# A change to a kernel

A Trainium2 kernel in raw Bass for eight cores. Each change is traced through the code before it is run; then its result is given, and at the end why.

## The inputs

From the reference program:

~~~python
kernel_name = 'mk_decoder_postln_d1_seqx_r8_7a4528'
~~~

The reference program's inputs, by name, type and shape, before any split over the cores:

~~~text
x: float32 [4, 256, 512]
ctx_4096: float32 [4, 1601, 512]
L0_attn_wq: float32 [512, 6144]
L0_attn_wkv: float32 [512, 8256]
L0_attn_wo: float32 [4096, 512]
L0_xattn_Wq: float32 [512, 512]
L0_xattn_bq: float32 [512]
L0_xattn_Wk: float32 [512, 512]
L0_xattn_bk: float32 [512]
L0_ffn_w_gate: float32 [256, 512]
L0_ffn_s_wgate: float32 [256]
L0_ffn_w_up: float32 [256, 512]
L0_ffn_s_wup: float32 [256]
L0_ffn_w_down: float32 [512, 256]
L0_ffn_s_wdown: float32 [512]
L0_ffn_inv_gate: float32 [512]
L0_ffn_inv_up: float32 [512]
L0_ffn_inv_inter: float32 [256]
~~~

## The kernel

This version passes the check below. Parts that the changes do not touch are left out, as marked.

~~~python
from contextlib import ExitStack
import concourse.bass as bass
from concourse import mybir
ALU = mybir.AluOpType
ACT = mybir.ActivationFunctionType
F32 = mybir.dt.float32
F32R = mybir.dt.float32r
BF16 = mybir.dt.bfloat16
AX_X = mybir.AxisListType.X
CORES = 8
P = 128
B, S, D = 4, 256, 512
HALVES = CORES // B
ROWS = S // HALVES
DC = D // P
H, DH = 32, 128
PAIRS = H // 2
DQ = 192
SCALE = DQ ** -0.5
NEG = -1e30
CTX = 1601
KEY_TILES = -(-CTX // P)
KEYS = KEY_TILES * P
CHUNKS = 4
TILES_OF = [KEY_TILES // CHUNKS] * (CHUNKS - 1) + [KEY_TILES - (CHUNKS - 1) * (KEY_TILES // CHUNKS)]
FIRST_TILE = [sum(TILES_OF[:j]) for j in range(CHUNKS)]
CHUNK_AT = [P * t for t in FIRST_TILE]
VALID = [P * t for t in TILES_OF[:-1]] + [CTX - CHUNK_AT[-1]]
WIDTHS = [w + w % 2 for w in VALID]
XSCALE = D ** -0.5
FI = 256
QMAX = 127.0
MAGIC = 12582912.0
LIMIT = 10.0
EPS = 1e-5
PIECE = 1024
RAW = 8
CTX_FIRST = 3
CTX_PIECES = -(-DC * sum(WIDTHS) // PIECE)
ROW_PIECES = (KEY_TILES + 1) // 2
def stream_order():
    by_turn = [[("k", 0), ("q", 0), ("v", 0)]]
    for p in range(PAIRS):
        now = [(m, p + 1) for m in "qkv"] if p + 1 < PAIRS else [("rows", j) for j in range(3)]
        now.append(("o", p))
        if CTX_FIRST <= p < CTX_FIRST + CTX_PIECES:
            now.append(("cols", p - CTX_FIRST))
        by_turn.append(now)
    last = [("rows", j) for j in range(3, ROW_PIECES)] + [("xq", 0), ("xq", 1), ("xk", 0), ("xk", 1)]
    return by_turn, last + [("ffn", j) for j in range(3)]
BY_TURN, LAST = stream_order()
ORDER = [k for now in BY_TURN for k in now] + LAST
INDEX = {k: n for n, k in enumerate(ORDER)}
def whole(k):
    return k in (("k", 0), ("q", 0), ("xq", 0), ("xq", 1), ("xk", 0), ("xk", 1))
def high_engine(k):
    return None if whole(k) else "dve" if k[0] == "cols" else "act"
def low_engine(k):
    return None if whole(k) else "pool" if k[0] in ("o", "cols") else "dve"
def count_on(engine_of, k):
    return sum(engine_of(j) == engine_of(k) for j in ORDER[:INDEX[k] + 1])
def width(k):
    if k == ("cols", CTX_PIECES - 1):
        return DC * sum(WIDTHS) - PIECE * (CTX_PIECES - 1)
    return D if k == ("rows", ROW_PIECES - 1) else PIECE
class Chain:
    def __init__(self, engine, semaphore):
        self.engine, self.semaphore, self.n = engine, semaphore, 0
    def step(self, ins):
        self.n += 1
        ins.then_inc(self.semaphore, 1)
    def settle(self):
        self.engine.wait_ge(self.semaphore, self.n)
def build(nc, x_cols, x_rows, mask_in, w_stream, ctx_cols, ctx_rows, xa_bq, xa_bk, ffn_rows, ident_in, out):
    ctx = ExitStack()
    with ctx:
        def sb(name, shape, dt):
            return ctx.enter_context(nc.sbuf_tensor(name, shape, dt))
        def sem(name):
            return ctx.enter_context(nc.semaphore(name))
# ... lines 81 to 97 left out
        x1 = sb("x1", [P, D], F32)
        x2 = sb("x2", [P, D], F32)
        xs = sb("xs", [P, KEYS], F32)
        rows = sb("rows", [P, 4 * D + FI], F32)
        qp = sb("qp", [P, 2, DC, P], F32R)
        qit = sb("qit", [P, 2, P], F32R)
        small = sb("small", [P, 128], F32)
        zeros = sb("zeros", [P, 512], BF16)
        nbias = small[:, 0:4]
        rsum = small[:, 4:8]
# ... lines 108 to 141 left out
        bank = [ctx.enter_context(nc.psum_tensor(f"bank{i}", [P, 512], F32)) for i in range(8)]
# ... lines 143 to 145 left out
        last_pv_bank = [pv_bank, v_bank]
        q_bank = [bank[7], bank[3], bank[1], bank[2]]
        x1t_bank = [bank[5], bank[6]]
        qp_bank = [bank[4], bank[6], bank[5], bank[0]]
# ... lines 150 to 152 left out
        xp_bank = [bank[3], bank[4]]
        gate_t_bank, up_t_bank = [bank[1], bank[6]], [bank[2], bank[0]]
        gu_bank, dn_bank = [bank[4], bank[3]], [bank[7], bank[2]]
        idle_bank = bank[5]
        landed = [sem(f"landed{i}") for i in range(RAW)]
        consts_in = sem("consts_in")
# ... lines 159 to 164 left out
        zeros_set = sem("zeros_set")
# ... lines 166 to 171 left out
        x_lo = sem("x_lo")
        ffn_rows_in = sem("ffn_rows_in")
        hi_done = {"act": sem("hi_by_act"), "dve": sem("hi_by_dve")}
        lo_done = {"dve": sem("lo_by_dve"), "pool": sem("lo_by_pool")}
# ... lines 176 to 192 left out
        o_mm = sem("o_mm")
        step = sem("step")
        x1_done = sem("x1_done")
        x1t_mm = sem("x1t_mm")
# ... lines 197 to 200 left out
        qp_mm = sem("qp_mm")
        qp_hi = sem("qp_hi")
# ... lines 203 to 217 left out
        quant_gate = sem("quant_gate")
        quant_up = sem("quant_up")
        gate_t_mm = sem("gate_t_mm")
        up_t_mm = sem("up_t_mm")
        gate_out = sem("gate_out")
        up_out = sem("up_out")
# ... lines 224 to 231 left out
        def source(k):
            if k[0] == "cols":
                return ctx_cols[k[1]][:, 0:width(k)]
            if k[0] == "rows":
                return ctx_rows[k[1]][:, 0:width(k)]
            if k[0] in "qkvo":
                return w_stream[4 * k[1] + "qkvo".index(k[0])]
            return w_stream[4 * PAIRS + {"xq": 0, "xk": 2, "ffn": 4}[k[0]] + k[1]]
        Q_SLOT, K_SLOT, V_SLOT, O_SLOT = 0, 2, 4, 6
        ROWS_IN = [(K_SLOT, (qk_mm, 2 * PAIRS - 2)), (V_SLOT, (v_mm, PAIRS - 1)), (Q_SLOT, (q_mm, PAIRS - 1)),
                   (K_SLOT + 1, (qk_mm, 2 * PAIRS)), (V_SLOT + 1, (v_mm, PAIRS)), (Q_SLOT + 1, (q_mm, PAIRS)),
                   (O_SLOT, (o_mm, PAIRS - 1))]
        def w_slot(k):
            return ROWS_IN[k[1]][0] if k[0] == "rows" else {"q": Q_SLOT, "k": K_SLOT, "v": V_SLOT, "o": O_SLOT}[k[0]] + k[1] % 2
        def parts(k):
            if k[0] in ("cols", "ffn"):
                a, w = PIECE * k[1], width(k)
                return cols_hi[:, a:a + w], cols_lo[:, a:a + w]
            return tuple(w[:, w_slot(k), 0:width(k)] for w in (w_hi, w_lo))
        def raw_of(k):
            return raw[:, INDEX[k] % RAW, 0:width(k)]
        def free(k):
            if k[0] == "rows":
                return ROWS_IN[k[1]][1]
            if k[0] == "ffn":
                last_column = PIECE * (k[1] + 1) - 1
                return xs_mm, sum(DC * at <= last_column for at in CHUNK_AT)
            if k[0] == "cols" or k[1] < 2:
                return None
            return {"q": (q_mm, k[1] - 1), "k": (qk_mm, 2 * (k[1] - 1)), "v": (v_mm, k[1] - 1), "o": (o_mm, k[1] - 1)}[k[0]]
        def raw_free(k):
            if k == ("k", 0):
                return qk_mm, 2
            if k == ("v", 0):
                return v_mm, 1
            if whole(k):
                return {"q": (q_mm, 1), "xq": (xq_mm, DC), "xk": (qp_mm, DC)}[k[0]]
            return low_count(k)
        def landing(k):
            n = INDEX[k]
            return landed[n % RAW], 16 * (n // RAW + 1)
        def high_count(k):
            return hi_done[high_engine(k)], count_on(high_engine, k)
        def low_count(k):
            return lo_done[low_engine(k)], count_on(low_engine, k)
        block = ctx.enter_context(nc.Block())
        @block.sync
        def _(sp):
# ... lines 280 to 285 left out
            for n, k in enumerate(ORDER):
# ... lines 287 to 294 left out
                if n == INDEX[("o", PAIRS // 2)]:
                    sp.dma_start(rows[:, :], ffn_rows).then_inc(ffn_rows_in, 16)
                    sp.dma_start(bq, xa_bq).then_inc(consts_in, 16)
                    sp.dma_start(bk, xa_bk).then_inc(consts_in, 16)
# ... lines 299 to 307 left out
        def _(pool):
            def low(k):
                hi, lo = parts(k)
                pool.wait_ge(*high_count(k))
                pool.tensor_tensor(lo, raw_of(k), hi.bitcast(F32), ALU.subtract).then_inc(lo_done["pool"], 1)
# ... lines 313 to 316 left out
            def deviation(n):
                pool.wait_ge(var_done, n)
                pool.tensor_tensor(rstd, var, minus_half, ALU.pow).then_inc(rstd_done, 1)
            pool.wait_ge(half_set, 1)
            deviation(1)
            deviation(2)
            pool.wait_ge(ffn_rows_in, 16)
            pool.wait_ge(xb_cast, 1)
            pool.tensor_tensor(xq[:, 1, :], x_bf, inv_x[:, 1, :], ALU.mult).then_inc(smooth, 1)
            deviation(3)
        @block.scalar
        def _(act):
            def high(k):
                act.wait_ge(*(landing(k) if k[0] != "ffn" else (ffn_scaled, k[1] + 1)))
                if free(k):
                    act.wait_ge(*free(k))
                nc.scalar.copy(parts(k)[0], raw_of(k)).then_inc(hi_done["act"], 1)
            def exp_scores(p):
                for h in range(2):
                    c = 2 * (p % 2) + h
                    act.wait_ge(masked, 2 * p + h + 1)
                    nc.scalar.activation(prob[:, h, :], s_bank[h][:, 0:S], ACT.Exp, bias=nbias[:, c:c + 1],
                                         scale=-1.0, accum_out=rsum[:, c:c + 1]).then_inc(exped, 1)
            def qk_high(p, h):
                act.wait_ge(qk_mm, 2 * p + h + 1)
                nc.scalar.copy(qkt[:, 0, h, :], qk_bank[h][:, 0:3 * P]).then_inc(qk_hi, 1)
            def q_copy(p):
                act.wait_ge(q_mm, p + 1)
                nc.scalar.copy(q_rows[:, :], v_bank[:, 0:S]).then_inc(q_out, 1)
            def v_copy(p):
                act.wait_ge(v_mm, p + 1)
                nc.scalar.copy(v[:, p % 2, :], (v_bank if p > 0 else v0_bank)[:, :]).then_inc(v_out, 1)
            def pt_copy(p):
                act.wait_ge(t_mm, p + 1)
                nc.scalar.copy(pt[:, :], t_bank[:, :]).then_inc(pt_out, 1)
            def at_high(p):
                act.wait_ge(pv_mm, p + 1)
                nc.scalar.copy(at[:, 0, :], pv_bank[:, 0:2 * P]).then_inc(at_hi, 1)
            def at_high_last(h):
                act.wait_ge(pv_mm, PAIRS + h)
                nc.scalar.copy(at[:, 0, h * P:(h + 1) * P], last_pv_bank[h][:, 0:P]).then_inc(at_hi, 1)
# ... lines 358 to 363 left out
            nc.scalar.copy(xt[:, 0, half:PIECE], x_f[:, half:PIECE]).then_inc(x_hi, 1)
            high(("v", 0))
            q_copy(0)
            for p in range(PAIRS):
# ... lines 368 to 371 left out
                if p == 1:
                    high(("o", 0))
                if p == 0:
                    high(mine[0])
                    qk_high(p, 0)
                    qk_high(p, 1)
                    high(mine[1])
                    v_copy(p)
                    high(mine[2])
                    continue
                high(mine[0])
                high(mine[1])
                qk_high(p, 0)
                high(mine[2])
                qk_high(p, 1)
                pt_copy(p - 1)
                high(mine[3])
                if p + 1 < PAIRS:
                    v_copy(p)
                    at_high(p - 1)
                else:
                    at_high(p - 1)
                    exp_scores(p)
                    v_copy(p)
            pt_copy(PAIRS - 1)
            at_high_last(0)
            at_high_last(1)
            for j in range(3, ROW_PIECES):
                high(("rows", j))
            for j in range(2):
                act.wait_ge(x1t_mm, j + 1)
                nc.scalar.copy(x1t[:, 2 * j:2 * j + 2, :].rearrange("p c t -> p (c t)"), x1t_bank[j][:, 0:S])\
                    .then_inc(x1t_out, 1)
            act.wait_ge(consts_in, 32)
            for c in range(DC):
                act.wait_ge(xq_mm, c + 1)
                nc.scalar.activation(qt[:, c, :], q_bank[c][:, 0:P], ACT.Identity, bias=bq[:, c:c + 1])\
                    .then_inc(xq_out, 1)
            for c in range(DC):
                act.wait_ge(qp_mm, c + 1)
                nc.scalar.copy(qp[:, 0, c, :], qp_bank[c][:, 0:P]).then_inc(qp_hi, 1)
            act.wait_ge(pad_set, 1)
            def exp_context(j):
                g = j // 2
                act.wait_ge(xb_done, g + 1)
                nc.scalar.activation(xs[:, CHUNK_AT[j]:CHUNK_AT[j] + VALID[j]], xs_bank[j][:, 0:VALID[j]], ACT.Exp,
                                     bias=xbias[:, g:g + 1], scale=XSCALE,
                                     accum_out=xsums[:, j:j + 1]).then_inc(x_exp, 1)
            def xp_high(j):
                act.wait_ge(xt_mm, j + 1)
                if j >= 2:
                    act.wait_ge(xpv_mm, j - 1)
                w = TILES_OF[j] * P
                nc.scalar.copy(ptx[:, j % 2, 0, 0:w], xp_bank[j % 2][:, 0:w]).then_inc(xp_hi, 1)
            high(("ffn", 0))
            high(("ffn", 1))
            exp_context(0)
            exp_context(1)
            xp_high(0)
            high(("ffn", 2))
            xp_high(1)
            exp_context(2)
            exp_context(3)
            act.wait_ge(gneg_done, 1)
            nc.scalar.activation(gw, gneg, ACT.Exp).then_inc(gw_done, 1)
            xp_high(2)
            xp_high(3)
            act.wait_ge(magic_set, 1)
            nc.scalar.activation(warm[:, 1:2], warm[:, 0:1], ACT.Silu)
            act.wait_ge(scale_done, 1)
            for j in range(2):
                half = xq[:, 0, j * S:(j + 1) * S]
                nc.scalar.activation(half, half, ACT.Identity, bias=magic, scale=qsc[:, 1:2]).then_inc(quant_gate, 1)
            for j in range(2):
                act.wait_ge(gate_t_mm, j + 1)
                nc.scalar.activation(qt8[:, 0, 2 * j:2 * j + 2, :].rearrange("p c t -> p (c t)"),
                                     gate_t_bank[j][:, 0:S], ACT.Identity, bias=neg_magic).then_inc(gate_out, 1)
            act.wait_ge(gu_mm, 1)
            nc.scalar.activation(silu, gu_bank[0][:, 0:FI], ACT.Silu, scale=qsc[:, 0:1]).then_inc(silu_done, 1)
            act.wait_ge(qi_mm, 1)
            nc.scalar.activation(qit[:, :, :].rearrange("p c t -> p (c t)"), t_bank[:, 0:2 * P], ACT.Identity,
                                 bias=neg_magic).then_inc(qi_out, 1)
        @block.vector
        def _(dve):
            ch = Chain(dve, step)
            def high(k):
                dve.wait_ge(*landing(k))
                if free(k):
                    dve.wait_ge(*free(k))
                nc.vector.tensor_copy(parts(k)[0], raw_of(k)).then_inc(hi_done["dve"], 1)
            def low(k):
                hi, lo = parts(k)
                dve.wait_ge(*high_count(k))
                nc.vector.tensor_tensor(lo, raw_of(k), hi.bitcast(F32), ALU.subtract).then_inc(lo_done["dve"], 1)
            def mask_scores(p):
                for h in range(2):
                    c = 2 * (p % 2) + h
                    dve.wait_ge(s_mm, 2 * p + h + 1)
                    sc = s_bank[h][:, 0:S]
                    nc.vector.tensor_tensor_reduce(sc, sc, mask[:, :], -SCALE, 3.0e38, ALU.add, ALU.min,
                                                   nbias[:, c:c + 1]).then_inc(masked, 1)
            def normalise(p):
                for h in range(2):
                    c = 2 * (p % 2) + h
                    dve.wait_ge(exped, 2 * p + h + 1)
                    nc.vector.reciprocal(rinv[:, c:c + 1], rsum[:, c:c + 1]).then_inc(inverted, 1)
                    dve.wait_ge(inverted, 2 * p + h + 1)
                    nc.vector.tensor_scalar(prob[:, h, :], prob[:, h, :], rinv[:, c:c + 1], None, ALU.mult)\
                        .then_inc(normed, 1)
            def qk_low(p, h):
                dve.wait_ge(qk_hi, 2 * p + h + 1)
                nc.vector.tensor_tensor(qkt[:, 1, h, :], qk_bank[h][:, 0:3 * P], qkt[:, 0, h, :].bitcast(F32),
                                        ALU.subtract).then_inc(qk_lo, 1)
            def at_low(p):
                dve.wait_ge(at_hi, p + 1)
                nc.vector.tensor_tensor(at[:, 1, :], pv_bank[:, 0:2 * P], at[:, 0, :].bitcast(F32),
                                        ALU.subtract).then_inc(at_lo, 1)
            nc.vector.memset(zeros[:, :], 0.0).then_inc(zeros_set, 1)
            nc.vector.memset(warm, 0.0).then_inc(warm_set, 1)
            nc.vector.memset(minus_half, -0.5).then_inc(half_set, 1)
# ... lines 492 to 501 left out
            for p in range(PAIRS):
# ... lines 503 to 509 left out
                    qk_low(p, 0)
                    qk_low(p, 1)
                    low(mine[1])
                    mask_scores(p)
                    low(mine[2])
                    continue
                low(mine[0])
                low(mine[1])
                qk_low(p, 0)
                low(mine[2])
                qk_low(p, 1)
                for k in BY_TURN[p + 1]:
                    if high_engine(k) == "dve":
                        high(k)
                at_low(p - 1)
            mask_scores(PAIRS - 1)
            normalise(PAIRS - 1)
            for h in range(2):
                dve.wait_ge(at_hi, PAIRS + h)
                nc.vector.tensor_tensor(at[:, 1, h * P:(h + 1) * P], last_pv_bank[h][:, 0:P],
                                        at[:, 0, h * P:(h + 1) * P].bitcast(F32), ALU.subtract).then_inc(at_lo, 1)
            norms = [0]
            def scaled(dst, src):
                return nc.vector.tensor_scalar(dst, src, mv[:, 0:1], rstd, ALU.subtract, ALU.mult)
            def part_stats(j, src):
                ch.settle()
                ch.step(nc.vector.bn_stats(stats[:, 6 * j:6 * j + 6], src))
            def moments(n_parts):
                ch.settle()
                ch.step(nc.vector.bn_aggr(mv, stats[:, 0:6 * n_parts]))
                ch.settle()
                nc.vector.tensor_scalar(var, mv[:, 1:2], EPS, None, ALU.add).then_inc(var_done, 1)
                norms[0] += 1
                dve.wait_ge(rstd_done, norms[0])
            HALF_ROW = [slice(j * D // 2, (j + 1) * D // 2) for j in range(2)]
            dve.wait_ge(o_mm, PAIRS)
            part_stats(0, o_bank[:, :])
            moments(1)
            for half in HALF_ROW:
                scaled(x1[:, half], o_bank[:, half]).then_inc(x1_done, 1)
            def scale_ffn(j):
                k = ("ffn", j)
                dve.wait_ge(*landing(k))
                w = raw_of(k).rearrange("p (c d) -> p c d", c=PIECE // s_ffn[j].shape[-1])
                nc.vector.tensor_tensor(w, w, s_ffn[j].unsqueeze(1).to_broadcast(w.shape), ALU.mult)\
                    .then_inc(ffn_scaled, 1)
            for j in range(3, ROW_PIECES):
                low(("rows", j))
            dve.wait_ge(ffn_rows_in, 16)
            scale_ffn(0)
            scale_ffn(1)
            for c in range(DC):
                dve.wait_ge(qp_hi, c + 1)
                nc.vector.tensor_tensor(qp[:, 1, c, :], qp_bank[c][:, 0:P], qp[:, 0, c, :].bitcast(F32),
                                        ALU.subtract).then_inc(qp_lo, 1)
            dve.wait_ge(cb_mm, 1)
            ch.step(nc.vector.tensor_scalar(cb, cb_bank[:, 0:1], XSCALE, None, ALU.mult))
            scale_ffn(2)
            def chunk_max(j):
                dve.wait_ge(xs_mm, j + 1)
                ch.step(nc.vector.reduce_max(mx[:, j:j + 1], xs_bank[j][:, 0:VALID[j]], AX_X))
            def group_bias(g):
                ch.settle()
                ch.step(nc.vector.reduce_max(gmax[:, g:g + 1], mx[:, 2 * g:2 * g + 2], AX_X))
                ch.settle()
                ch.step(nc.vector.tensor_scalar(gmax[:, g:g + 1], gmax[:, g:g + 1], XSCALE, cb, ALU.mult, ALU.add))
                ch.settle()
                nc.vector.tensor_tensor(xbias[:, g:g + 1], cb, gmax[:, g:g + 1], ALU.subtract).then_inc(xb_done, 1)
            def xp_low(j):
                dve.wait_ge(xp_hi, j + 1)
                w = TILES_OF[j] * P
                nc.vector.tensor_tensor(ptx[:, j % 2, 1, 0:w], xp_bank[j % 2][:, 0:w],
                                        ptx[:, j % 2, 0, 0:w].bitcast(F32), ALU.subtract).then_inc(xp_lo, 1)
            chunk_max(0)
            chunk_max(1)
            group_bias(0)
            low(("ffn", 0))
            chunk_max(2)
            xp_low(0)
            low(("ffn", 1))
            chunk_max(3)
            group_bias(1)
            xp_low(1)
            dve.wait_ge(xb_done, 2)
            ch.settle()
            ch.step(nc.vector.reduce_max(xtop, gmax, AX_X))
            ch.settle()
            nc.vector.tensor_scalar(gneg, gmax, xtop, None, ALU.subtract).then_inc(gneg_done, 1)
            low(("ffn", 2))
            xp_low(2)
            xp_low(3)
            dve.wait_ge(x_exp, CHUNKS)
            for g in range(2):
                ch.step(nc.vector.reduce_sum(gsum[:, g:g + 1], xsums[:, 2 * g:2 * g + 2], AX_X))
            ch.settle()
            dve.wait_ge(gw_done, 1)
            ch.step(nc.vector.tensor_tensor(gsum, gsum, gw, ALU.mult))
            ch.settle()
            ch.step(nc.vector.reduce_sum(xsum, gsum, AX_X))
            ch.settle()
            ch.step(nc.vector.reciprocal(xinv, xsum))
            ch.settle()
            ch.step(nc.vector.tensor_scalar(gw, gw, xinv, None, ALU.mult))
            ch.settle()
            dve.wait_ge(xpv_mm, 2)
            ch.step(nc.vector.scalar_tensor_tensor(x2[:, :], early_bank[:, :], gw[:, 0:1], x1[:, :], ALU.mult, ALU.add))
            ch.settle()
            for j, half in enumerate(HALF_ROW):
                dve.wait_ge(xpv_mm, 5 + j)
                ch.step(nc.vector.scalar_tensor_tensor(x2[:, half], late_bank[j][:, 0:D // 2], gw[:, 1:2], x2[:, half],
                                                       ALU.mult, ALU.add))
                part_stats(j, x2[:, half])
            moments(2)
            scaled(x_bf, x2[:, :]).then_inc(xb_cast, 1)
            dve.wait_ge(xb_cast, 1)
            dve.wait_ge(ffn_rows_in, 16)
            ch.step(nc.vector.tensor_tensor(xq[:, 0, :], x_bf, inv_x[:, 0, :], ALU.mult))
            def scale_of(x_, k):
                scale, recip, amax = qsc[:, 2 * k:2 * k + 1], qsc[:, 2 * k + 1:2 * k + 2], qsc[:, 6 + k:7 + k]
                ch.settle()
                ch.step(nc.vector.tensor_reduce(amax, x_, AX_X, ALU.max, apply_absolute_value=True))
                ch.settle()
                ch.step(nc.vector.tensor_scalar(scale, amax, 1.0 / QMAX, 1e-8, ALU.mult, ALU.max))
                ch.settle()
                return nc.vector.reciprocal(recip, scale)
            def quantise(x_, k):
                return nc.vector.tensor_scalar(x_, x_, qsc[:, 2 * k + 1:2 * k + 2], MAGIC, ALU.mult, ALU.add)
            scale_of(xq[:, 0, :], 0).then_inc(scale_done, 1)
            dve.wait_ge(smooth, 1)
            ch.step(scale_of(xq[:, 1, :], 1))
            ch.settle()
            for half in HALF_ROW:
                quantise(xq[:, 1, half], 1).then_inc(quant_up, 1)
            for j in range(2):
                dve.wait_ge(up_t_mm, j + 1)
                nc.vector.tensor_scalar(qt8[:, 1, 2 * j:2 * j + 2, :].rearrange("p c t -> p (c t)"),
                                        up_t_bank[j][:, 0:S], -MAGIC, None, ALU.add).then_inc(up_out, 1)
            ch.step(scaled(x2[:, :], x2[:, :]))
            dve.wait_ge(gu_mm, 2)
            dve.wait_ge(silu_done, 1)
            ch.step(nc.vector.scalar_tensor_tensor(silu, gu_bank[1][:, 0:FI], qsc[:, 2:3], silu, ALU.mult, ALU.mult))
            ch.settle()
            ch.step(nc.vector.tensor_scalar(in_bf, silu, LIMIT, -LIMIT, ALU.min, ALU.max))
            ch.settle()
            ch.step(nc.vector.tensor_tensor(in_xs, in_bf, inv_i, ALU.mult))
            ch.settle()
            ch.step(scale_of(in_xs, 2))
            ch.settle()
            quantise(in_xs, 2).then_inc(qi_done, 1)
            for j, half in enumerate(HALF_ROW):
                dve.wait_ge(dn_mm, j + 1)
                ch.step(nc.vector.scalar_tensor_tensor(y[:, half], dn_bank[j][:, 0:D // 2], qsc[:, 4:5], x2[:, half],
                                                       ALU.mult, ALU.add))
                part_stats(j, y[:, half])
            moments(2)
            for half in HALF_ROW:
                scaled(y[:, half], y[:, half]).then_inc(y_done, 1)
        @block.tensor
        def _(pe):
            def three(out_, lhs, rhs, steps, start=True, stop=True):
                n, k = 3 * len(steps), 0
                for st in steps:
                    for a, b in ((0, 0), (0, 1), (1, 0)):
                        ins = nc.tensor.matmul(out_, lhs(a, st), rhs(b, st), start=start and k == 0,
                                               stop=stop and k == n - 1)
                        k += 1
                return ins
            def exact(out_, lhs, rhs, steps):
                for st in steps:
                    ins = nc.tensor.matmul(out_, lhs(st), rhs(st), start=st == 0, stop=st == len(steps) - 1)
                return ins
            def keep_clock(n):
                for _ in range(n):
                    nc.tensor.matmul(idle_bank[:, :], zeros[:, 0:P], zeros[:, :], start=True, stop=True)
            w_parts = (w_hi, w_lo)
            def q_project(p):
                slot = w_slot(("q", p))
                pe.wait_ge(*low_count(("q", p)))
                if p > 1:
                    pe.wait_ge(v_out, p)
                three(v_bank[:, 0:S], lambda a, c: xt4[:, a, c, P:2 * P],
                      lambda b, c: w_parts[b][:, slot, c * S:(c + 1) * S], range(DC)).then_inc(q_mm, 1)
            def k_project(p, h):
                slot = w_slot(("k", p))
                pe.wait_ge(qk_lo, 2 * (p - 1) + h + 1)
                pe.wait_ge(*low_count(("k", p)))
                three(qk_bank[h][:, P:3 * P], lambda a, c: w_parts[a][:, slot, h * D + c * P:h * D + (c + 1) * P],
                      lambda b, c: xt4[:, b, c, :], range(DC))
                if h == 0:
                    pe.wait_ge(q_out, p + 1)
                transpose_q(h)
            def transpose_q(h):
                nc.tensor.transpose(qk_bank[h][:, 0:P], q_rows[:, h * P:(h + 1) * P], ident[:, :]).then_inc(qk_mm, 1)
            def first_pair():
                k_raw, q_raw, v_raw = (raw_of((m, 0)) for m in "kqv")
                for h in range(2):
                    for c in range(DC):
                        if h == 0 and c == 0:
                            pe.wait_ge(x_front_in, 16)
                            pe.wait_ge(first_k_in, 16)
                        if h == 0 and c == 2:
                            pe.wait_ge(x_back_in, 16)
                        if h == 1 and c == 0:
                            keep_clock(2)
                            pe.wait_ge(*landing(("k", 0)))
                        a = h * D + c * P
                        nc.tensor.matmul(qk_bank[h][:, P:3 * P], k_raw[:, a:a + P], x_f4[:, c, :],
                                         start=c == 0, stop=c == DC - 1)
                keep_clock(2)
                pe.wait_ge(*landing(("q", 0)))
                exact(v_bank[:, 0:S], lambda c: x_f4[:, c, P:2 * P], lambda c: q_raw[:, c * S:(c + 1) * S],
                      range(DC)).then_inc(q_mm, 1)
                pe.wait_ge(*landing(("v", 0)))
                exact(v0_bank[:, 0:S], lambda c: x_f4[:, c, 0:P], lambda c: v_raw[:, c * S:(c + 1) * S], range(DC))
                pe.wait_ge(q_out, 1)
                pe.wait_ge(ident_set, 16)
                transpose_q(0)
                transpose_q(1)
                pe.wait_ge(x_lo, 2)
                pe.wait_ge(*low_count(("v", 0)))
                slot = w_slot(("v", 0))
                three(v0_bank[:, S:2 * S], lambda a, c: xt4[:, a, c, P:2 * P],
                      lambda b, c: w_parts[b][:, slot, c * S:(c + 1) * S], range(DC)).then_inc(v_mm, 1)
                scores(0)
            def v_project(p, r):
                slot = w_slot(("v", p))
                if r == 0:
                    pe.wait_ge(*low_count(("v", p)))
                    pe.wait_ge(v_out, p)
                ins = three(v_bank[:, r * S:(r + 1) * S], lambda a, c: xt4[:, a, c, r * P:(r + 1) * P],
                            lambda b, c: w_parts[b][:, slot, c * S:(c + 1) * S], range(DC))
                if r == 1:
                    ins.then_inc(v_mm, 1)
            def scores(p):
                for h in range(2):
                    pe.wait_ge(qk_lo, 2 * p + h + 1)
                    if p > 0:
                        pe.wait_ge(exped, 2 * (p - 1) + h + 1)
                    three(s_bank[h][:, 0:S], lambda a, _: qkt[:, a, h, 0:P], lambda b, _: qkt[:, b, h, P:3 * P],
                          [0]).then_inc(s_mm, 1)
            def transpose_p(p):
                if p > 0:
                    pe.wait_ge(pt_out, p)
                for h in range(2):
                    pe.wait_ge(normed, 2 * p + h + 1)
                    for r in range(2):
                        ins = nc.tensor.transpose(t_bank[:, (2 * h + r) * P:(2 * h + r + 1) * P],
                                                  prob[:, h, r * P:(r + 1) * P], ident[:, :])
                ins.then_inc(t_mm, 1)
            def attend_head(p, h, out_):
                return exact(out_, lambda r: v[:, p % 2, r * S + h * P:r * S + (h + 1) * P],
                             lambda r: pt[:, (2 * h + r) * P:(2 * h + r + 1) * P], range(2))
            def attend(p):
                pe.wait_ge(v_out, p + 1)
                pe.wait_ge(pt_out, p + 1)
                if p > 0:
                    pe.wait_ge(at_lo, p)
                for h in range(2):
                    ins = attend_head(p, h, pv_bank[:, h * P:(h + 1) * P])
                ins.then_inc(pv_mm, 1)
            def output_head(p, h, stop=False):
                slot = w_slot(("o", p))
                if h == 0:
                    pe.wait_ge(*low_count(("o", p)))
                    pe.wait_ge(at_lo, p + 1)
                return three(o_bank[:, :], lambda a, _: at[:, a, h * P:(h + 1) * P],
                             lambda b, _: w_parts[b][:, slot, h * D:(h + 1) * D], [0], start=False, stop=stop)
            def output(p):
                output_head(p, 0)
                output_head(p, 1).then_inc(o_mm, 1)
            def output_last():
                slot = w_slot(("o", PAIRS - 1))
                pe.wait_ge(*low_count(("o", PAIRS - 1)))
                for h in range(2):
                    for part, (a, b) in enumerate(((0, 0), (0, 1), (1, 0))):
                        if part != 1:
                            pe.wait_ge((at_hi, at_lo)[a], PAIRS + h)
                        ins = nc.tensor.matmul(o_bank[:, :], at[:, a, h * P:(h + 1) * P],
                                               w_parts[b][:, slot, h * D:(h + 1) * D], start=False,
                                               stop=h == 1 and part == 2)
                ins.then_inc(o_mm, 1)
            pe.wait_ge(zeros_set, 1)
            keep_clock(9)
            first_pair()
            for p in range(1, PAIRS):
                q_project(p)
                if p == 2:
                    pe.wait_ge(own_in, 16)
                    nc.tensor.matmul(o_bank[:, :], ident[:, :], x_own[:, :], start=True, stop=False)
                if p > 1:
                    output(p - 2)
                k_project(p, 0)
                k_project(p, 1)
                if p > 1:
                    transpose_p(p - 1)
                v_project(p, 0)
                if p == 1:
                    transpose_p(0)
                if p + 1 == PAIRS:
                    attend(p - 1)
                    scores(p)
                v_project(p, 1)
                if p < PAIRS - 1:
                    attend(p - 1)
                if p + 1 < PAIRS:
                    scores(p)
            output_head(PAIRS - 2, 0)
            transpose_p(PAIRS - 1)
            output_head(PAIRS - 2, 1).then_inc(o_mm, 1)
            pe.wait_ge(v_out, PAIRS)
            pe.wait_ge(pt_out, PAIRS)
            for h in range(2):
                attend_head(PAIRS - 1, h, last_pv_bank[h][:, 0:P]).then_inc(pv_mm, 1)
            output_last()
            keep_clock(8)
            for j in range(2):
                pe.wait_ge(x1_done, j + 1)
                for i in range(2):
                    c = 2 * j + i
                    ins = nc.tensor.transpose(x1t_bank[j][:, i * P:(i + 1) * P], x1[:, c * P:(c + 1) * P], ident[:, :])
                ins.then_inc(x1t_mm, 1)
            def by_halves(banks, name, operand, ready, done):
                for j in range(2):
                    pe.wait_ge(*ready(j))
                    for c in range(DC):
                        for k in (2 * j, 2 * j + 1):
                            a = (k % 2) * D + c * P
                            ins = nc.tensor.matmul(banks[c][:, 0:P], raw_of((name, j))[:, a:a + P], operand[:, k, :],
                                                   start=k == 0, stop=k == DC - 1)
                        if j == 1:
                            ins.then_inc(done, 1)
            for j in range(2):
                pe.wait_ge(*landing(("xq", j)))
            by_halves(q_bank, "xq", x1t, lambda j: (x1t_out, j + 1), xq_mm)
            for j in range(2):
                pe.wait_ge(*landing(("xk", j)))
            by_halves(qp_bank, "xk", qt, lambda j: (xq_out, 2 * j + 2), qp_mm)
            exact(cb_bank[:, 0:1], lambda k: qt[:, k, :], lambda k: bk[:, k:k + 1], range(DC)).then_inc(cb_mm, 1)
            def context_scores(j):
                base = DC * CHUNK_AT[j]
                pe.wait_ge(*low_count(("cols", (base + DC * WIDTHS[j] - 1) // PIECE)))
                for k in range(DC):
                    if j == 0:
                        pe.wait_ge(qp_lo, k + 1)
                    ins = three(xs_bank[j][:, 0:WIDTHS[j]], lambda a, _: qp[:, a, k, :],
                                lambda b, _: (cols_hi, cols_lo)[b][:, base + k * WIDTHS[j]:
                                                                   base + (k + 1) * WIDTHS[j]],
                                [0], start=k == 0, stop=k == DC - 1)
                ins.then_inc(xs_mm, 1)
            def transpose_context(j):
                pe.wait_ge(x_exp, j + 1)
                if j >= 2:
                    pe.wait_ge(xp_lo, j - 1)
                for i in range(TILES_OF[j]):
                    ins = nc.tensor.transpose(xp_bank[j % 2][:, i * P:(i + 1) * P],
                                              xs[:, (FIRST_TILE[j] + i) * P:(FIRST_TILE[j] + i + 1) * P], ident[:, :])
                ins.then_inc(xt_mm, 1)
            def attend_context(j, out_, cols):
                pe.wait_ge(xp_lo, j + 1)
                for i in range(TILES_OF[j]):
                    tile = FIRST_TILE[j] + i
                    k = ("rows", tile // 2)
                    pe.wait_ge(*low_count(k))
                    at_ = (tile % 2) * D + cols.start
                    ins = three(out_, lambda a, _: ptx[:, j % 2, a, i * P:(i + 1) * P],
                                lambda b, _: w_parts[b][:, w_slot(k), at_:at_ + cols.stop - cols.start], [0],
                                start=j % 2 == 0 and i == 0, stop=j % 2 == 1 and i == TILES_OF[j] - 1)
                ins.then_inc(xpv_mm, 1)
            context_scores(0)
            context_scores(1)
            context_scores(2)
            transpose_context(0)
            context_scores(3)
            transpose_context(1)
            attend_context(0, early_bank[:, :], slice(0, D))
            transpose_context(2)
            attend_context(1, early_bank[:, :], slice(0, D))
            transpose_context(3)
            for j in (2, 3):
                for half in range(2):
                    attend_context(j, late_bank[half][:, 0:D // 2], slice(half * D // 2, (half + 1) * D // 2))
            keep_clock(23)
            pe.wait_ge(*low_count(("ffn", 1)))
            def transpose_quantised(w, j, ready, banks, done):
                pe.wait_ge(ready, j + 1)
                for i in range(2):
                    c = 2 * j + i
                    ins = nc.tensor.transpose(banks[j][:, i * P:(i + 1) * P], xq[:, w, c * P:(c + 1) * P], ident[:, :])
                ins.then_inc(done, 1)
            def project_quantised(w, j, ready):
                pe.wait_ge(ready, j + 1)
                for c in (2 * j, 2 * j + 1):
                    for part in range(2):
                        a = w * PIECE + c * FI
                        ins = nc.tensor.matmul(gu_bank[w][:, 0:FI], qt8[:, w, c, :],
                                               (cols_hi, cols_lo)[part][:, a:a + FI],
                                               start=c == 0 and part == 0, stop=c == DC - 1 and part == 1)
                if j == 1:
                    ins.then_inc(gu_mm, 1)
            for j in range(2):
                transpose_quantised(0, j, quant_gate, gate_t_bank, gate_t_mm)
            project_quantised(0, 0, gate_out)
            transpose_quantised(1, 0, quant_up, up_t_bank, up_t_mm)
            project_quantised(0, 1, gate_out)
            transpose_quantised(1, 1, quant_up, up_t_bank, up_t_mm)
            for j in range(2):
                project_quantised(1, j, up_out)
            keep_clock(10)
            pe.wait_ge(*low_count(("ffn", 2)))
            pe.wait_ge(qi_done, 1)
            for c in range(2):
                ins = nc.tensor.transpose(t_bank[:, c * P:(c + 1) * P], in_xs[:, c * P:(c + 1) * P], ident[:, :])
            ins.then_inc(qi_mm, 1)
            pe.wait_ge(qi_out, 1)
            for j in range(2):
                for c in range(2):
                    for part in range(2):
                        a = 2 * PIECE + c * D + j * D // 2
                        ins = nc.tensor.matmul(dn_bank[j][:, 0:D // 2], qit[:, c, :],
                                               (cols_hi, cols_lo)[part][:, a:a + D // 2],
                                               start=c == 0 and part == 0, stop=c == 1 and part == 1)
                ins.then_inc(dn_mm, 1)
_ARGS = ["x_cols", "x_rows", "mask_in", "w_stream", "ctx_cols", "ctx_rows", "xa_bq", "xa_bk", "ffn_rows", "ident_in"]
def kernel(x, ctx_4096, L0_attn_wq, L0_attn_wkv, L0_attn_wo, L0_xattn_Wq, L0_xattn_bq, L0_xattn_Wk, L0_xattn_bk,
           L0_ffn_w_gate, L0_ffn_s_wgate, L0_ffn_w_up, L0_ffn_s_wup, L0_ffn_w_down, L0_ffn_s_wdown,
           L0_ffn_inv_gate, L0_ffn_inv_up, L0_ffn_inv_inter):
    import numpy as np
    import concourse.bacc as bacc
    from concourse.bass_utils import run_bass_kernel_spmd
    def tiles(a):
        a = np.asarray(a)
        return np.ascontiguousarray(a.reshape(-1, P, a.shape[-1]).transpose(1, 0, 2)).reshape(P, -1)
    wq = np.asarray(L0_attn_wq).reshape(D, H, DQ)[:, :, :DH]
    wkv = np.asarray(L0_attn_wkv)
    wk = wkv[:, :H * DH].reshape(D, H, DH)
    wv = wkv[:, H * DH:2 * H * DH].reshape(D, PAIRS, 2 * DH)
    wo = np.asarray(L0_attn_wo).reshape(PAIRS, 2 * DH, D)
    w_stream = np.empty((4 * PAIRS + 7, P, PIECE), np.float32)
    for p in range(PAIRS):
        w_stream[4 * p] = tiles(wq[:, 2 * p:2 * p + 2].reshape(D, 2 * DH))
        w_stream[4 * p + 1] = np.concatenate([tiles(wk[:, 2 * p + h]) for h in range(2)], 1)
        w_stream[4 * p + 2] = tiles(wv[:, p])
        w_stream[4 * p + 3] = tiles(wo[p])
    w_stream[4 * PAIRS:4 * PAIRS + 2] = tiles(np.asarray(L0_xattn_Wq).T).reshape(P, 2, PIECE).transpose(1, 0, 2)
    w_stream[4 * PAIRS + 2:4 * PAIRS + 4] = tiles(L0_xattn_Wk).reshape(P, 2, PIECE).transpose(1, 0, 2)
    for n, w in enumerate((L0_ffn_w_gate, L0_ffn_w_up, L0_ffn_w_down)):
        w_stream[4 * PAIRS + 4 + n] = tiles(np.asarray(w).T)
    x_all, c_all = np.asarray(x), np.asarray(ctx_4096)
    rows = np.concatenate([np.asarray(a) for a in (L0_ffn_inv_gate, L0_ffn_inv_up, L0_ffn_inv_inter, L0_ffn_s_wgate,
                                                   L0_ffn_s_wup, L0_ffn_s_wdown)])
    shared = {
        "w_stream": w_stream,
        "xa_bq": np.ascontiguousarray(np.asarray(L0_xattn_bq).reshape(DC, P).T),
        "xa_bk": np.ascontiguousarray(np.asarray(L0_xattn_bk).reshape(DC, P).T),
        "ffn_rows": np.ascontiguousarray(np.broadcast_to(rows, (P, rows.size))),
        "ident_in": np.eye(P, dtype=np.float32),
    }
    in_maps = []
    for core in range(CORES):
        b, half = divmod(core, HALVES)
        own = x_all[b, half * ROWS:(half + 1) * ROWS]
        other = x_all[b, (1 - half) * ROWS:(2 - half) * ROWS]
        mask = np.zeros((P, S), np.float32)
        mask[:, :P] = 0.0 if half else NEG
        mask[:, P:][~np.tri(P, dtype=bool)] = NEG
        cols = np.zeros((P, CTX_PIECES * PIECE), np.float32)
        for j in range(CHUNKS):
            part = np.zeros((D, WIDTHS[j]), np.float32)
            part[:, :VALID[j]] = c_all[b, CHUNK_AT[j]:CHUNK_AT[j] + VALID[j]].T
            cols[:, DC * CHUNK_AT[j]:DC * (CHUNK_AT[j] + WIDTHS[j])] = tiles(part)
        cols = cols.reshape(P, CTX_PIECES, PIECE).transpose(1, 0, 2)
        ctx_pad = np.zeros((2 * ROW_PIECES * P, D), np.float32)
        ctx_pad[:CTX] = c_all[b]
        ctx_rows = ctx_pad.reshape(ROW_PIECES, 2, P, D).transpose(0, 2, 1, 3).reshape(-1, P, PIECE)
# ... lines 984 to 992 left out
    args = [nc.dram_tensor(n, in_maps[0][n].shape, mybir.dt.from_np(in_maps[0][n].dtype), kind="ExternalInput").ap()
            for n in _ARGS]
    out = nc.dram_tensor("out", [P, D], F32, kind="ExternalOutput").ap()
# ... lines 996 to 999 left out
~~~

## The check

Each version is built for the chip and then run in the instruction-level simulator with its race detector on. The run must end, and the outputs must be finite and agree with the reference within bounds. A version can fail by a data race, a semaphore race, a deadlock, NaN or inf, wrong values, a read of memory that it has not written, or a refusal by the build. The simulator fills memory that was never written with NaN and refuses most reads of bytes that still belong to an earlier tile. The race detector takes semaphore waits and drains, with what follows from them, as order. Queue order serves between TensorE's matmuls and transposes, except in the row-tile case below; on another engine it does not order a compute instruction's write after an earlier compute instruction's read, whatever the distance. It also counts as data races, when nothing orders them, two engines on one PSUM bank and 32-partition quadrant, reads included; two matmuls from different row tiles of one tiling mode into one bank and quadrant; and two Pool instructions in which different Q7 cores both read or both write the same 16 partitions, the cores being counted from each operand's start partition. A wait on an engine's compute instruction covers its earlier compute instructions. Most reads of SBUF or PSUM bytes last written under another tensor's name are refused, padding included.

## Change 1, to the kernel above

~~~diff
--- before.py
+++ after.py
@@ -428,13 +428,13 @@
             exp_context(0)
             exp_context(1)
             xp_high(0)
-            high(("ffn", 2))
             xp_high(1)
             exp_context(2)
             exp_context(3)
             act.wait_ge(gneg_done, 1)
             nc.scalar.activation(gw, gneg, ACT.Exp).then_inc(gw_done, 1)
             xp_high(2)
+            high(("ffn", 2))
             xp_high(3)
             act.wait_ge(magic_set, 1)
             nc.scalar.activation(warm[:, 1:2], warm[:, 0:1], ACT.Silu)
@@ -555,16 +555,15 @@
                     .then_inc(ffn_scaled, 1)
             for j in range(3, ROW_PIECES):
                 low(("rows", j))
-            dve.wait_ge(ffn_rows_in, 16)
-            scale_ffn(0)
-            scale_ffn(1)
             for c in range(DC):
                 dve.wait_ge(qp_hi, c + 1)
                 nc.vector.tensor_tensor(qp[:, 1, c, :], qp_bank[c][:, 0:P], qp[:, 0, c, :].bitcast(F32),
                                         ALU.subtract).then_inc(qp_lo, 1)
             dve.wait_ge(cb_mm, 1)
             ch.step(nc.vector.tensor_scalar(cb, cb_bank[:, 0:1], XSCALE, None, ALU.mult))
-            scale_ffn(2)
+            dve.wait_ge(ffn_rows_in, 16)
+            scale_ffn(0)
+            scale_ffn(1)
             def chunk_max(j):
                 dve.wait_ge(xs_mm, j + 1)
                 ch.step(nc.vector.reduce_max(mx[:, j:j + 1], xs_bank[j][:, 0:VALID[j]], AX_X))
@@ -590,13 +589,14 @@
             chunk_max(3)
             group_bias(1)
             xp_low(1)
+            scale_ffn(2)
             dve.wait_ge(xb_done, 2)
             ch.settle()
             ch.step(nc.vector.reduce_max(xtop, gmax, AX_X))
             ch.settle()
             nc.vector.tensor_scalar(gneg, gmax, xtop, None, ALU.subtract).then_inc(gneg_done, 1)
+            xp_low(2)
             low(("ffn", 2))
-            xp_low(2)
             xp_low(3)
             dve.wait_ge(x_exp, CHUNKS)
             for g in range(2):
@@ -644,7 +644,6 @@
                 dve.wait_ge(up_t_mm, j + 1)
                 nc.vector.tensor_scalar(qt8[:, 1, 2 * j:2 * j + 2, :].rearrange("p c t -> p (c t)"),
                                         up_t_bank[j][:, 0:S], -MAGIC, None, ALU.add).then_inc(up_out, 1)
-            ch.step(scaled(x2[:, :], x2[:, :]))
             dve.wait_ge(gu_mm, 2)
             dve.wait_ge(silu_done, 1)
             ch.step(nc.vector.scalar_tensor_tensor(silu, gu_bank[1][:, 0:FI], qsc[:, 2:3], silu, ALU.mult, ALU.mult))
@@ -656,6 +655,8 @@
             ch.step(scale_of(in_xs, 2))
             ch.settle()
             quantise(in_xs, 2).then_inc(qi_done, 1)
+            ch.step(scaled(x2[:, :], x2[:, :]))
+            ch.settle()
             for j, half in enumerate(HALF_ROW):
                 dve.wait_ge(dn_mm, j + 1)
                 ch.step(nc.vector.scalar_tensor_tensor(y[:, half], dn_bank[j][:, 0:D // 2], qsc[:, 4:5], x2[:, half],
@@ -821,7 +822,7 @@
             for h in range(2):
                 attend_head(PAIRS - 1, h, last_pv_bank[h][:, 0:P]).then_inc(pv_mm, 1)
             output_last()
-            keep_clock(8)
+            keep_clock(10)
             for j in range(2):
                 pe.wait_ge(x1_done, j + 1)
                 for i in range(2):
@@ -844,6 +845,7 @@
             for j in range(2):
                 pe.wait_ge(*landing(("xk", j)))
             by_halves(qp_bank, "xk", qt, lambda j: (xq_out, 2 * j + 2), qp_mm)
+            keep_clock(3)
             exact(cb_bank[:, 0:1], lambda k: qt[:, k, :], lambda k: bk[:, k:k + 1], range(DC)).then_inc(cb_mm, 1)
             def context_scores(j):
                 base = DC * CHUNK_AT[j]
@@ -888,7 +890,7 @@
             for j in (2, 3):
                 for half in range(2):
                     attend_context(j, late_bank[half][:, 0:D // 2], slice(half * D // 2, (half + 1) * D // 2))
-            keep_clock(23)
+            keep_clock(22)
             pe.wait_ge(*low_count(("ffn", 1)))
             def transpose_quantised(w, j, ready, banks, done):
                 pe.wait_ge(ready, j + 1)
@@ -908,10 +910,10 @@
                     ins.then_inc(gu_mm, 1)
             for j in range(2):
                 transpose_quantised(0, j, quant_gate, gate_t_bank, gate_t_mm)
+            transpose_quantised(1, 0, quant_up, up_t_bank, up_t_mm)
             project_quantised(0, 0, gate_out)
-            transpose_quantised(1, 0, quant_up, up_t_bank, up_t_mm)
+            transpose_quantised(1, 1, quant_up, up_t_bank, up_t_mm)
             project_quantised(0, 1, gate_out)
-            transpose_quantised(1, 1, quant_up, up_t_bank, up_t_mm)
             for j in range(2):
                 project_quantised(1, j, up_out)
             keep_clock(10)
@@ -920,6 +922,7 @@
             for c in range(2):
                 ins = nc.tensor.transpose(t_bank[:, c * P:(c + 1) * P], in_xs[:, c * P:(c + 1) * P], ident[:, :])
             ins.then_inc(qi_mm, 1)
+            keep_clock(2)
             pe.wait_ge(qi_out, 1)
             for j in range(2):
                 for c in range(2):
~~~

### Trace

1. Hunks, in order.
 - ACT: `high(("ffn", 2))` moves from after `xp_high(0)` to after `xp_high(2)`. Touches `hi_done["act"]`, `cols_hi`.
 - DVE: the `ffn_rows_in` wait and `scale_ffn(0)`, `scale_ffn(1)` move after the `cb` step. Touches `raw`, `ffn_scaled`.
 - DVE: `scale_ffn(2)` moves after `xp_low(1)`; `xp_low(2)` now precedes `low(("ffn", 2))`. Touches `xp_lo`, `lo_done["dve"]`.
 - DVE: `scaled(x2, x2)` moves after `quantise(in_xs, 2)`, with a settle added.
 - PE: `keep_clock(8)` becomes 10, and `keep_clock(23)` becomes 22.
 - PE: new `keep_clock(3)` between the `xk` `by_halves` and the `cb` matmuls. Touches `idle_bank`.
 - PE: `transpose_quantised(1, 0)` and `(1, 1)` each move one place earlier.
 - PE: new `keep_clock(2)` after the `qi_mm` increment.

2. ACT move. Do its waits form a cycle?
 - `xp_high(2)` needs `xt_mm` 3 and `xpv_mm` 1. The third transpose needs `x_exp` 3 and `xp_lo` 1, and `attend_context(0)` needs `xp_lo` 1. None of these needs ffn 2.
 - `high(("ffn", 2))` needs `ffn_scaled` 3. DVE gives it after `xp_low(1)`, which needs `xp_hi` 2, issued earlier on ACT.
 - `free`: `CHUNK_AT` is 0, 384, 768, 1152, so `DC*at` is 0, 1536, 3072, 4608. The last column 3071 gives `xs_mm` 2, which chunk 1's scores reach.
 - No cycle. The ffn pieces still run 0, 1, 2, so the `hi_done` counts hold.

3. DVE `scale_ffn` moves.
 - ACT's `high(("ffn", 0))` waits `ffn_scaled` 1. DVE reaches that increment after `qp_lo` and `cb_mm`, which depend on ACT's `qp_hi`, issued earlier.
 - `dve.wait_ge(ffn_rows_in, 16)` still precedes the first `s_ffn` read, and `scale_ffn` itself waits on `landing(k)`.
 - ffn 0 lies eight places after rows 3 in `ORDER`. `raw_free` names `low_count` of rows 3 for that slot; the DMA loop that would use it is left out, and it is unchanged.
 - With `xp_low(2)` ahead of `low(("ffn", 2))`, DVE needs `xp_hi` 3. ACT increments that before its ffn 2 copy. Then `low` needs that copy, which needs `ffn_scaled` 3, already issued on DVE. `xp_low(3)` follows `xp_high(3)`. No cycle.

4. Moved `scaled(x2, x2)`.
 - It reads `mv` and `rstd` of the second normalisation. The next `bn_aggr` into `mv` and the next `var_done` come only in the final `moments(2)`.
 - The added `ch.settle()` completes the x2 write before `y` reads it. Earlier x2 accesses were settled by `scale_of`'s settles. That closes it.

5. `keep_clock(10)` after `output_last()`. `idle_bank = bank[5]`, and `x1t_bank[0]` is `bank[5]` too. The x1 transposes come later on PE, so they overwrite it in queue order. Only the count grows at an existing place.

6. New `keep_clock(3)`. Who still uses `bank[5]` there?
 - `qp_bank = [bank[4], bank[6], bank[5], bank[0]]`, so the c = 2 result of the `xk` product lies in `bank[5]`, columns 0 to 127.
 - `by_halves` with j = 1 runs c = 0 to 3. The last matmul of c = 2 brings `qp_mm` to 3, and c = 3 brings it to 4. PE then goes straight on to `nc.tensor.matmul(idle_bank[:, :], zeros[:, 0:P], zeros[:, :], start=True, stop=True)`, three times, over all 512 columns and 128 partitions of `bank[5]`.
 - Readers: ACT, `act.wait_ge(qp_mm, 3)` then `copy(qp[:, 0, 2, :], qp_bank[2][:, 0:P])`; and DVE, `dve.wait_ge(qp_hi, 3)` then the subtract from `qp_bank[2]`.
 - Is there a PE wait on those reads before the idle matmuls? `keep_clock` contains none. The last PE wait before it is `ready(1)`, `xq_out` 4, which ACT raises before any `qp_hi` copy. The first PE wait on `qp_lo` is in `context_scores(0)`, after the idle matmuls.
 - So PE's write and the ACT and DVE reads of one bank and all its quadrants are unordered. The Trainium skill's PSUM page says that such a pair raises a bank collision and that the hardware does not arbitrate.
 - The values are also at stake: the third output block would be replaced by zeros whenever the idle matmuls win.

7. Remaining PE places.
 - `transpose_quantised(1, 0)` needs `quant_up` 1. DVE issues it after `smooth`, with no need of gate results, so there is no cycle. `up_t_bank` (banks 2 and 0) is apart from `gate_t_bank` (1 and 6) and `gu_bank` (4 and 3).
 - `keep_clock(2)` writes `bank[5]` while ACT may read `t_bank`. That bank's line is left out. `dn_bank` is banks 7 and 2, clear of it.

8. Weighing. The waits still resolve, so a deadlock is not expected. The idle matmuls in `bank[5]` against ACT's and DVE's reads of `qp_bank[2]` are unordered on every schedule. Wrong values could follow, but the race detector should meet the pair first. The forecast is a data race at `keep_clock(3)`.

Verdict before the run: it fails with a data race (chance of passing: 3 in 100).

### Result

The version failed with a data race.

~~~text
PsumBankConflict: PSUM bank conflict (core 0): Activation READ(bank5) and the earlier PE WRITE(bank5) both use PSUM bank 5, partitions 0-31, and nothing orders them: the earlier instruction is PE instruction #1343 and engine Activation is only synchronized with PE instructions through #1338.
Prior Instruction I-3082 :  PE Matmult out=[dt.float32@bank5_set:[[512, 128], [1, 512]]] in=[dt.bfloat16@zeros_set:[[512, 128], [1, 512]], dt.bfloat16@zeros_set:[[512, 128], [1, 128]]] start_tensor_calc=True stop_tensor_calc=True tile_size=(128, 128) tile_position=(0, 0) 
Current Instruction I-771 : ACT TensorCopy wait:S[qp_mm]>=3 out=[dt.float32r@qp_set+256:[[1024, 128], [1, 128]]] in=[dt.float32@bank5_set:[[512, 128], [1, 128]]]  update:S[qp_hi]++1
~~~

## Trying a fix

Step 6 found this fault. In the message, PE #1343 (I-3082) is an idle matmul of `keep_clock(3)` in bank 5, and I-771 is ACT's copy from `qp_bank[2]`, ordered after PE only through #1338. PE must wait for `qp_lo` 3, which covers both readers of that bank.

~~~diff
--- before.py
+++ after.py
@@ -846,4 +846,5 @@
                 pe.wait_ge(*landing(("xk", j)))
             by_halves(qp_bank, "xk", qt, lambda j: (xq_out, 2 * j + 2), qp_mm)
+            pe.wait_ge(qp_lo, 3)
             keep_clock(3)
             exact(cb_bank[:, 0:1], lambda k: qt[:, k, :], lambda k: bk[:, k:k + 1], range(DC)).then_inc(cb_mm, 1)
~~~

DVE raises `qp_lo` to 3 after its own read of bank 5 and after `qp_hi` 3, so both readers precede the idle matmuls. Those counts need only `qp_mm` 3, already issued, and DVE meets `cb_mm` only after the `qp_lo` loop, so no cycle arises. The remaining risk is `keep_clock(2)`: the line of `t_bank` is left out, and bank 5 there would give a second race. Likely it is another bank. Chance of passing: 87 in 100.

The patched version failed with a data race.

~~~text
PsumBankConflict: PSUM bank conflict (core 0): Activation READ(bank5) and the earlier PE WRITE(bank5) both use PSUM bank 5, partitions 0-31, and nothing orders them: the earlier instruction is PE instruction #1528 and engine Activation is only synchronized with PE instructions through #1526. Two engines may not access one 2048-byte PSUM bank within the same 32-partition quadrant at the same time, reads included and whether or not their bytes overlap (here partitions 0-127 on PE and 0-127 on Activation): the bank is one single-ported RAM per partition and the hardware does not arbitrate. On trn2 the NEFF runs to completion and NRT reports TRAINIUM_NC_ERROR_TYPE_PSUM_COLLISION (NRT_EXEC_COMPLETED_WITH_ERR, code 1004), a colliding read can return corrupted data and a colliding Activation or DVE write is mostly dropped; measured for every pairing of a PE write, an Activation read or write and a DVE read or write in one block, clean across quadrants and across banks. Order the two with a semaphore wait, or put them on different banks. (neuron-cc's scheduler fences such pairs, in a pass co
~~~

### A second try, on top of the first

The first fault is gone; a second one that it hid now shows. From the last matmul of c = 2 at #1338, the printed loops put the two `qi_mm` transposes at #1525 and #1526, so PE #1528 is the last matmul of the added `keep_clock(2)`. ACT waits for `qi_mm` 1, which orders it through #1526 only, and then reads `t_bank` into `qit`. The message names bank 5, so `t_bank` is bank 5, the same as `idle_bank`. The idle matmuls can overwrite the transposes while ACT reads them. Waiting for `qi_out` first would order the pair but empty the gap that these matmuls fill. Another bank keeps them there. `gate_t_bank[0]`, bank 1, is done with: PE has waited for `gate_out` 1, and nothing reads the bank later.

~~~diff
--- before.py
+++ after.py
@@ -680,7 +680,7 @@
                     ins = nc.tensor.matmul(out_, lhs(st), rhs(st), start=st == 0, stop=st == len(steps) - 1)
                 return ins
-            def keep_clock(n):
+            def keep_clock(n, spare=idle_bank):
                 for _ in range(n):
-                    nc.tensor.matmul(idle_bank[:, :], zeros[:, 0:P], zeros[:, :], start=True, stop=True)
+                    nc.tensor.matmul(spare[:, :], zeros[:, 0:P], zeros[:, :], start=True, stop=True)
             w_parts = (w_hi, w_lo)
             def q_project(p):
@@ -924,5 +924,5 @@
                 ins = nc.tensor.transpose(t_bank[:, c * P:(c + 1) * P], in_xs[:, c * P:(c + 1) * P], ident[:, :])
             ins.then_inc(qi_mm, 1)
-            keep_clock(2)
+            keep_clock(2, gate_t_bank[0])
             pe.wait_ge(qi_out, 1)
             for j in range(2):
~~~

At that place ACT reads only bank 5 and the idle matmuls write bank 1, whose reader PE has waited for. The down product goes to banks 7 and 2, so no group in bank 1 is open. All other calls keep `idle_bank`, and no wait or count changes. The remaining risk is a third fault in the last steps, such as the moved `scaled(x2, x2)`, but its settles cover it. Chance of passing: 93 in 100.

The patched version passed the check.

The run confirms both repairs together; it was not on a chip. The patch cures both faults. It gives up overlap: the idle and `cb` matmuls now start behind `qp_lo` 3, where a free bank would have spared that wait. "Likely it is another bank" was a guess at a left-out line and false: `t_bank` is bank 5. "Those counts need only `qp_mm` 3" is false: DVE's `low(("rows", j))` waits come first.

## Why change 1 failed

A PE write must be ordered against every other engine's access to the same bank and quadrant. Where such an access must still find the old data, PE has to wait for it. Queue order binds PE alone, and `keep_clock` contains no wait. Before the change PE wrote nothing to `bank[5]` between the `xk` product and its `qp_lo` waits in `context_scores(0)`: the `cb` matmuls went to `cb_bank`. The DVE subtract is a second reader, so a wait for `qp_hi` 3 alone would have left it open.

The second fault breaks the same rule. The transposes of `in_xs` leave their result in `t_bank`, and before the change the next PE instruction waited for `qi_out` 1, which ACT raises with its read. The added `keep_clock(2)` wrote ahead of that wait.

A chip could give wrong values at either place: the Trainium skill's PSUM page says that a TensorE write at the same time as a ScalarE read on one bank and quadrant raises `PSUM_COLLISION`, and that colliding reads mostly return wrong data. A full overwrite by zero products before the copy would also lose the third block, or the transposed `in_xs` (not run).

The trace in hindsight. The forecast was right. Step 6 decided it: it placed c = 2 in `bank[5]`, counted `qp_mm` to 3 and found no PE wait on the readers before `keep_clock(3)`. The first message names the PE and ACT pair; the DVE reader is not named.

One clause of step 3 is wrong: in the failing version `cb_mm` does not depend on `qp_hi`, since its matmuls read `qt` and `bk` behind PE's wait for `xq_out` 4; ACT raises that earlier still, so the step's conclusion stands. Step 3 rested partly on the left-out DMA loop; the patched version keeps the same moves and passed.

Step 7 left the bank of `t_bank` open, and step 8 did not weigh that doubt. The first failing run could not settle it, because it stopped at the earlier pair. The run of the first try did: `t_bank` is bank 5, and `keep_clock(2)` was a second race.

To carry over. When filler matmuls are added at a new place in a kernel, look up every alias of their target bank and check that every other engine's access to the bank quadrants they write is ordered against the filler, and that nothing still needed from the bank is overwritten.
